# A change to a kernel

A Trainium2 kernel in raw Bass. Each change is traced through the code before it is run; then its result is given, and at the end why.

## The inputs

The reference program's inputs, by name, type and shape:

~~~text
dense_ctx: float32 [512, 16]
ids: int32 [512, 26]
tbl_0: float32 [1000, 32]
tbl_1: float32 [125000, 32]
tbl_2: float32 [12500, 32]
tbl_3: float32 [125000, 32]
tbl_4: float32 [1250, 32]
tbl_5: float32 [125000, 32]
tbl_6: float32 [12500, 32]
tbl_7: float32 [1250, 32]
tbl_8: float32 [125000, 32]
tbl_9: float32 [1000, 32]
tbl_10: float32 [125000, 32]
tbl_11: float32 [12500, 32]
tbl_12: float32 [1000, 32]
tbl_13: float32 [125000, 32]
tbl_14: float32 [1250, 32]
tbl_15: float32 [1000, 32]
tbl_16: float32 [125000, 32]
tbl_17: float32 [12500, 32]
tbl_18: float32 [1000, 32]
tbl_19: float32 [12500, 32]
tbl_20: float32 [1000, 32]
tbl_21: float32 [1000, 32]
tbl_22: float32 [1250, 32]
tbl_23: float32 [1000, 32]
tbl_24: float32 [1000, 32]
tbl_25: float32 [1000, 32]
W_top1: float32 [272, 512]
b_top1: float32 [512]
W_top2: float32 [512, 256]
b_top2: float32 [256]
W_top3: float32 [256, 1]
L0_rec_W1: float32 [128, 26, 26]
L0_rec_b1: float32 [128]
L0_rec_W2: float32 [128, 128, 26]
L0_rec_b2: float32 [128]
~~~

## The kernel

This version passes the check below.

~~~python
import concourse.bass as bass
from concourse import mybir
from concourse.alu_op_type import AluOpType as ALU
from contextlib import ExitStack
FIELDS, K, BATCH, HID = 26, 32, 512, 128
CHUNK = 128
CHUNKS = BATCH // CHUNK
QUADS = 4
GROUPS = CHUNK // QUADS
STARTS, SIZES = (0, 8, 17), (8, 9, 9)
D, E, F = 0, 1, 2
PARTS = (E, F, D)
ND, NE, NF = SIZES
TRI = [n * (n + 1) // 2 for n in SIZES]
ROWS_AT = (0, TRI[0], TRI[0] + TRI[1])
ONE = sum(TRI)
NY = ONE + 1
NEF = NE * NF
NX = NEF + NE + NF
CY = FIELDS + 1
CX = ND + 1
PCOLS = NY + NX
CROSS = 225
RCOLS = NY + CROSS
YB, XB = 4, 8
U1, U2 = 512, 256
def shift_row(part, s):
    return ROWS_AT[part] + sum(SIZES[part] - t for t in range(s))
def tower_kernel(nc, dense_t, ids, tables, w_top1, b_top1, w_top2, b_top2, w_top3, w1, b1, w2t, b2, out):
    f32, i32 = mybir.dt.float32, mybir.dt.int32
    ACT = mybir.ActivationFunctionType
    assert NY <= 128 and NX <= 128 and NEF + ND * (NE + NF) == CROSS == NE * (ND + NF) + NF * ND
    with ExitStack() as ctx:
        def sb(name, shape, dt=f32):
            return ctx.enter_context(nc.sbuf_tensor(name, shape, dt))
        def sem(name):
            return ctx.enter_context(nc.semaphore(name))
        def view(t, offset, dims, at=0, parts=128):
            row = 1
            for n in t.shape[1:]:
                row *= n
            return bass.AP(t, at * row + offset, [[row, parts]] + [list(d) for d in dims])
        ids_all = sb("ids_all", [128, CHUNKS, FIELDS], i32)
        ids_now = sb("ids_now", [128, FIELDS], i32)
        rows = sb("rows", [128, FIELDS, K])
        emb = sb("emb", [128, GROUPS, FIELDS])
        blk = sb("blk", [128, GROUPS, QUADS, CY])
        prod = sb("prod", [128, GROUPS, PCOLS])
        t_y = sb("t_y", [NY, CY, CHUNK])
        t_x = sb("t_x", [NX, CX, CHUNK])
        w1_raw = sb("w1_raw", [128, FIELDS, FIELDS])
        wq = sb("wq", [128, FIELDS, FIELDS])
        w2 = sb("w2", [128, FIELDS, HID])
        wq_y = sb("wq_y", [128, NY])
        wq_cross = sb("wq_cross", [128, 3, CROSS])
        wq_x = sb("wq_x", [128, CX, NX])
        r = sb("r", [128, FIELDS, RCOLS])
        v_y = sb("v_y", [NY, FIELDS, HID])
        v_x = sb("v_x", [NEF, ND, HID])
        u_y = sb("u_y", [NY, HID])
        u_x = sb("u_x", [NX, CX, HID])
        ident = sb("ident", [128, 128])
        b2_col = sb("b2_col", [128, 1])
        kb2 = sb("kb2", [128, 1])
        z = sb("z", [128, 2, CHUNK])
        dense = sb("dense", [16, BATCH])
        wt1 = sb("wt1", [128, 2, U1])
        wt1d = sb("wt1d", [16, U1])
        bt1 = sb("bt1", [128, U1 // 128])
        wt2 = sb("wt2", [128, U1 // 128, U2])
        bt2 = sb("bt2", [128, U2 // 128])
        wt3 = sb("wt3", [128, U2 // 128])
        h1 = sb("h1", [128, U1 // 128, CHUNK])
        h2 = sb("h2", [128, U2 // 128, CHUNK])
        y = sb("y", [1, BATCH])
        bank = [ctx.enter_context(nc.psum_tensor(f"bank{n}", [128, 512], f32)) for n in range(8)]
        ps_y, ps_x = bank[0:2], bank[2:4]
        ps_z = bank[4:6]
        ps_h1, ps_h2 = bank[6], bank[7]
        ps_out = ps_h2[:, U2:U2 + CHUNK]
        ids_loaded, w1_loaded, w2_loaded, b1_loaded = sem("ids_loaded"), sem("w1_loaded"), sem("w2_loaded"), sem("b1_loaded")
        mlp_loaded, b2_loaded = sem("mlp_loaded"), sem("b2_loaded")
        ids_copied = sem("ids_copied")
        rows_in = [sem(f"rows_in{p}") for p in range(3)]
        rows_used = [sem(f"rows_used{p}") for p in range(3)]
        blk_copied = sem("blk_copied")
        presets = sem("presets")
        ident_ready = sem("ident_ready")
        dve_done = sem("dve_done")
        wq_ready = sem("wq_ready")
        cross_mm, cross_out = sem("cross_mm"), sem("cross_out")
        cross_added = sem("cross_added")
        turned, turned_out = sem("turned"), sem("turned_out")
        kb2_ready = sem("kb2_ready")
        prod_ready = sem("prod_ready")
        y_mm, x_mm = sem("y_mm"), sem("x_mm")
        y_out, x_out = sem("y_out"), sem("x_out")
        z2_mm, z1_mm, z2_out, z1_out = sem("z2_mm"), sem("z1_mm"), sem("z2_out"), sem("z1_out")
        h1_mm, h1_out, h2_mm, h2_out = sem("h1_mm"), sem("h1_out"), sem("h2_mm"), sem("h2_out")
        out_mm, out_out, stored = sem("out_mm"), sem("out_out"), sem("stored")
        NYB, NXB = GROUPS // YB, GROUPS // XB
        TURN_U = [("uy", 0, 1)] + [("ux", n, min(4, CX - n)) for n in range(0, CX, 4)]
        TURN_V = [("vx", n, 4) for n in range(0, ND, 4)] + [("vy", n, min(4, FIELDS - n)) for n in range(0, FIELDS, 4)]
        U1T, U2T = U1 // 128, U2 // 128
        CROSS_BANKS = 6
        block = ctx.enter_context(nc.Block())
        @block.sync
        def _(sp):
            sp.dma_start(ids_all[:, :, :], ids.rearrange("(c p) f -> p c f", p=CHUNK)).then_inc(ids_loaded, 16)
            sp.dma_start(w1_raw[:, :, :], w1).then_inc(w1_loaded, 16)
            half = FIELDS // 2
            sp.dma_start(w2[:, 0:half, :], w2t[:, 0:half, :]).then_inc(w2_loaded, 16)
            sp.dma_start(w2[:, half:, :], w2t[:, half:, :]).then_inc(w2_loaded, 16)
            sp.dma_start(wt1[:, :, :], w_top1[0:2 * HID, :].rearrange("(t p) n -> p t n", p=128)).then_inc(mlp_loaded, 16)
            sp.dma_start(wt1d[:, :], w_top1[2 * HID:, :]).then_inc(mlp_loaded, 16)
            sp.dma_start(dense[:, :], dense_t).then_inc(mlp_loaded, 16)
            sp.dma_start(wt2[:, :, :], w_top2.rearrange("(t p) n -> p t n", p=128)).then_inc(mlp_loaded, 16)
            sp.dma_start(bt1[:, :], b_top1).then_inc(mlp_loaded, 16)
            sp.dma_start(bt2[:, :], b_top2).then_inc(mlp_loaded, 16)
            sp.dma_start(wt3[:, :], w_top3).then_inc(mlp_loaded, 16)
            sp.wait_ge(out_out, CHUNKS)
            sp.dma_start(out, y[:, :]).then_inc(stored, 16)
            sp.wait_ge(stored, 16)
        MLP_LOADS = 7 * 16
        @block.gpsimd
        def _(pool):
            pool.memset(ident[:, :], 0.0).then_inc(ident_ready, 1)
            pool.wait_ge(ident_ready, 1)
            pool.affine_select(out=ident[:, :], in_=ident[:, :], compare_op=ALU.not_equal, fill=1.0, base=0,
                               pattern=[[-1, 128]], channel_multiplier=1).then_inc(ident_ready, 1)
            pool.wait_ge(ids_loaded, 16)
            def gather(c, first):
                for n, p in enumerate(PARTS):
                    at, size = STARTS[p], SIZES[p]
                    if not first:
                        pool.wait_ge(rows_used[p], c)
                    pool.tensor_copy(ids_now[:, at:at + size], ids_all[:, c, at:at + size]).then_inc(ids_copied, 1)
                    pool.wait_ge(ids_copied, 3 * c + n + 1)
                    pool.nop(nofuse=True)
                    for f in range(at, at + size):
                        pool.indirect_dma_start(
                            rows[:, f, :], None, tables[f],
                            bass.IndirectOffsetOnAxis(ap=ids_now[:, f:f + 1], axis=0)).then_inc(rows_in[p], 16)
            gather(0, True)
            with pool.Fori(1, CHUNKS) as c:
                gather(c, False)
        def diagonal(part, s):
            return view(wq, STARTS[part] * (FIELDS + 1) + s, [(FIELDS + 1, SIZES[part] - s)])
        @block.vector
        def _(dve):
            steps = [0]
            def settle(instruction):
                steps[0] += 1
                instruction.then_inc(dve_done, 1)
                dve.wait_ge(dve_done, steps[0])
            dve.memset(wq_x[:, :, :], 0.0)
            settle(dve.memset(blk[:, :, :, :], 0.0))
            for q in range(QUADS):
                dve.memset(blk[32 * q:32 * q + 32, :, q, 0:1], 1.0)
            dve.memset(prod[:, :, ONE:ONE + 1], 1.0).then_inc(presets, 1)
            dve.wait_ge(w1_loaded, 16)
            settle(dve.tensor_tensor(wq[:, :, :], w1_raw[:, :, :], w1_raw[:, :, :].rearrange("p a b -> p b a"), ALU.add))
            settle(dve.tensor_copy(view(wq, 0, [(FIELDS + 1, FIELDS)]), view(w1_raw, 0, [(FIELDS + 1, FIELDS)])))
            d0, e0, f0 = STARTS
            for p in range(3):
                for s in range(SIZES[p]):
                    at = shift_row(p, s)
                    dve.tensor_copy(wq_y[:, at:at + SIZES[p] - s], diagonal(p, s))
            def block_of(out_t, offset, a0, na, c0, nc_):
                step = nc_
                if isinstance(offset, tuple):
                    offset, step = offset
                return dve.tensor_copy(view(out_t, offset, [(step, na), (1, nc_)]), wq[:, a0:a0 + na, c0:c0 + nc_])
            block_of(wq_cross, 0, e0, NE, f0, NF)
            block_of(wq_cross, NEF, d0, ND, e0, NE + NF)
            block_of(wq_cross, (CROSS, ND + NF), e0, NE, d0, ND)
            block_of(wq_cross, (CROSS + ND, ND + NF), e0, NE, f0, NF)
            block_of(wq_cross, CROSS + NE * (ND + NF), f0, NF, d0, ND)
            block_of(wq_cross, 2 * CROSS, f0, NF, d0, ND + NE)
            block_of(wq_cross, 2 * CROSS + NF * (ND + NE), e0, NE, d0, ND).then_inc(wq_ready, 1)
            block_of(wq_x, 0, e0, NE, f0, NF)
            dve.tensor_copy(view(wq_x, NX + NEF, [(NX, ND), (1, NE + NF)]),
                            wq[:, e0:, 0:ND].rearrange("p i j -> p j i")).then_inc(wq_ready, 1)
            def products(c, first):
                for p in PARTS:
                    at, size = STARTS[p], SIZES[p]
                    dve.wait_ge(rows_in[p], 16 * size * (c + 1))
                    if not first:
                        dve.wait_ge(blk_copied, 3 * c)
                    dve.transpose(emb[:, :, at:at + size].rearrange("p g f -> p f g"),
                                  rows[:, at:at + size, :]).then_inc(rows_used[p], 1)
                    dve.wait_ge(rows_used[p], c + 1)
                    if p == PARTS[0] and not first:
                        dve.wait_ge(x_mm, NXB * c)
                    for s in range(size):
                        row = shift_row(p, s)
                        last = dve.tensor_tensor(prod[:, :, row:row + size - s], emb[:, :, at:at + size - s],
                                                 emb[:, :, at + s:at + size], ALU.mult)
                    if p == F:
                        one_f = [(FIELDS, GROUPS), (0, NE), (1, NF)]
                        e_one = [(FIELDS, GROUPS), (1, NE), (0, NF)]
                        dve.tensor_tensor(view(prod, NY, [(PCOLS, GROUPS), (NF, NE), (1, NF)]),
                                          view(emb, e0, e_one), view(emb, f0, one_f), ALU.mult)
                        dve.tensor_copy(prod[:, :, NY + NEF:], emb[:, :, e0:])
                last.then_inc(prod_ready, 1)
            products(0, True)
            dve.wait_ge(cross_out, FIELDS)
            other, single = NY, NY + NEF
            wide = ND + NE
            def add_cross(which):
                for s in range(which, ND):
                    rows_at = shift_row(D, s)
                    dst = view(r, e0 * RCOLS + rows_at, [(1, ND - s), (RCOLS, NE + NF)])
                    src = single + ((s * RCOLS) if which == 0 else s * (NE + NF))
                    dve.tensor_tensor(dst, dst, view(r, src, [(RCOLS + NE + NF, ND - s), (1, NE + NF)]), ALU.add)
                for p, o in ((E, F), (F, E)):
                    for s in range(which, SIZES[p]):
                        rows_at = shift_row(p, s)
                        src = STARTS[p] * RCOLS + other + ((s * RCOLS) if which == 0 else s * wide)
                        for c0, n, slot in ((0, ND, 0), (STARTS[o], SIZES[o], ND)):
                            dst = view(r, c0 * RCOLS + rows_at, [(1, SIZES[p] - s), (RCOLS, n)])
                            dve.tensor_tensor(dst, dst, view(r, src + slot, [(RCOLS + wide, SIZES[p] - s), (1, n)]), ALU.add)
                dst = view(r, NY, [(NF, NE), (1, NF), (RCOLS, ND)])
                tail = NY + NE * wide
                if which == 0:
                    src = view(r, f0 * RCOLS + tail, [(ND, NE), (RCOLS, NF), (1, ND)])
                else:
                    src = view(r, e0 * RCOLS + tail, [(RCOLS, NE), (ND, NF), (1, ND)])
                return dve.tensor_tensor(dst, dst, src, ALU.add)
            settle(add_cross(0))
            add_cross(1).then_inc(cross_added, 1)
            with dve.Fori(1, CHUNKS) as c:
                products(c, False)
        @block.scalar
        def _(act):
            act.dma_start(wq_y[:, ONE:ONE + 1], b1).then_inc(b1_loaded, 16)
            act.dma_start(b2_col[:, :], b2).then_inc(b2_loaded, 16)
            act.wait_ge(b2_loaded, 16)
            act.activation(kb2[:, :], b2_col[:, :], ACT.Copy, scale=float(K)).then_inc(kb2_ready, 1)
            act.wait_ge(kb2_ready, 1)
            for c in range(FIELDS):
                act.wait_ge(cross_mm, c + 1)
                act.activation(r[:, c, :], bank[c % CROSS_BANKS][:, 0:RCOLS], ACT.Copy).then_inc(cross_out, 1)
            def turn_out(turns, first):
                for n, (what, c0, m) in enumerate(turns):
                    dst = {"uy": u_y, "ux": u_x, "vx": v_x, "vy": v_y}[what]
                    src = bank[(first + n) % 8]
                    act.wait_ge(turned, first + n + 1)
                    if what == "uy":
                        ins = act.activation(u_y[:, :], src[0:NY, 0:HID], ACT.Copy)
                    else:
                        ins = act.activation(dst[:, c0:c0 + m, :].rearrange("p c h -> p (c h)"),
                                             src[0:dst.shape[0], 0:m * HID], ACT.Copy)
                    ins.then_inc(turned_out, 1)
            def blk_copy(c, first):
                for n, p in enumerate(PARTS):
                    at, size = STARTS[p], SIZES[p]
                    act.wait_ge(rows_used[p], c + 1)
                    if n == 0 and not first:
                        act.wait_ge(x_mm, NXB * c)
                    for q in range(QUADS):
                        ins = act.activation(blk[32 * q:32 * q + 32, :, q, 1 + at:1 + at + size],
                                             emb[32 * q:32 * q + 32, :, at:at + size], ACT.Copy)
                    ins.then_inc(blk_copied, 1)
            def t_out(c):
                for n in range(NYB):
                    act.wait_ge(y_mm, NYB * c + n + 1)
                    act.activation(
                        view(t_y, n * YB, [(32, QUADS), (CHUNK, CY), (1, YB)], parts=NY),
                        view(ps_y[n % 2], 0, [(CY, QUADS), (1, CY), (QUADS * CY, YB)], parts=NY),
                        ACT.Copy).then_inc(y_out, 1)
                    if n % 2 == 1:
                        m = n // 2
                        act.wait_ge(x_mm, NXB * c + m + 1)
                        act.activation(
                            view(t_x, m * XB, [(32, QUADS), (CHUNK, CX), (1, XB)], parts=NX),
                            view(ps_x[m % 2], 0, [(CX, QUADS), (1, CX), (QUADS * CX, XB)], parts=NX),
                            ACT.Copy).then_inc(x_out, 1)
            def z_out(c, which, mm, done, bias):
                act.wait_ge(mm, c + 1)
                if bias is None:
                    act.activation(z[:, which, :], ps_z[which][:, 0:CHUNK], ACT.Copy).then_inc(done, 1)
                else:
                    act.activation(z[:, which, :], ps_z[which][:, 0:CHUNK], ACT.Identity, bias=bias).then_inc(done, 1)
            def h1_relu(c):
                act.wait_ge(h1_mm, c + 1)
                for t in range(U1T):
                    ins = act.activation(h1[:, t, :], ps_h1[:, t * CHUNK:(t + 1) * CHUNK], ACT.Relu, bias=bt1[:, t:t + 1])
                ins.then_inc(h1_out, 1)
            def h2_relu(c):
                act.wait_ge(h2_mm, c + 1)
                for t in range(U2T):
                    ins = act.activation(h2[:, t, :], ps_h2[:, t * CHUNK:(t + 1) * CHUNK], ACT.Relu, bias=bt2[:, t:t + 1])
                ins.then_inc(h2_out, 1)
            def out_copy(c):
                act.wait_ge(out_mm, c + 1)
                act.activation(y[0:1, bass.ts(c, CHUNK)], ps_out[0:1, :], ACT.Copy).then_inc(out_out, 1)
            def chunk(c, first, last):
                t_out(c)
                if not first:
                    h1_relu(c - 1)
                if not last:
                    blk_copy(c + 1, False)
                if first:
                    turn_out(TURN_V, len(TURN_U))
                z_out(c, 1, z2_mm, z2_out, kb2[:, 0:1])
                if not first:
                    h2_relu(c - 1)
                z_out(c, 0, z1_mm, z1_out, None)
                if not first:
                    out_copy(c - 1)
            act.wait_ge(presets, 1)
            blk_copy(0, True)
            turn_out(TURN_U, 0)
            act.wait_ge(mlp_loaded, MLP_LOADS)
            chunk(0, True, False)
            with act.Fori(1, CHUNKS - 1) as c:
                chunk(c, False, False)
            chunk(CHUNKS - 1, False, True)
            h1_relu(CHUNKS - 1)
            h2_relu(CHUNKS - 1)
            out_copy(CHUNKS - 1)
        @block.tensor
        def _(pe):
            part_of = [p for p in range(3) for _ in range(SIZES[p])]
            pe.wait_ge(wq_ready, 1)
            pe.wait_ge(w2_loaded, 32)
            pe.wait_ge(b1_loaded, 16)
            for c in range(FIELDS):
                if c >= CROSS_BANKS:
                    pe.wait_ge(cross_out, c - CROSS_BANKS + 1)
                ps = bank[c % CROSS_BANKS]
                pe.matmul(ps[:, 0:NY], w2[:, c, :], wq_y[:, :], start=True, stop=True)
                pe.matmul(ps[:, NY:RCOLS], w2[:, c, :], wq_cross[:, part_of[c], :], start=True, stop=True).then_inc(cross_mm, 1)
            def turn(turns, first):
                for n, (what, c0, m) in enumerate(turns):
                    if first + n >= 8:
                        pe.wait_ge(turned_out, first + n - 7)
                    ps = bank[(first + n) % 8]
                    for j in range(m):
                        src = {"uy": wq_y[:, :], "ux": wq_x[:, min(c0 + j, CX - 1), :],
                               "vx": r[:, c0 + j, NY:NY + NEF], "vy": r[:, c0 + j, 0:NY]}[what]
                        ins = pe.transpose(ps[0:src.shape[1], j * HID:(j + 1) * HID], src, ident[:, :])
                    ins.then_inc(turned, 1)
            def t_matmuls(c, first):
                pe.wait_ge(prod_ready, c + 1)
                pe.wait_ge(blk_copied, 3 * (c + 1))
                for n in range(NYB):
                    if not first or n >= 2:
                        pe.wait_ge(y_out, NYB * c + n - 1)
                    for j in range(YB):
                        g = n * YB + j
                        ins = pe.matmul(ps_y[n % 2][0:NY, j * QUADS * CY:(j + 1) * QUADS * CY], prod[:, g, 0:NY],
                                        blk[:, g, :, :].rearrange("p q c -> p (q c)"), start=True, stop=True)
                    ins.then_inc(y_mm, 1)
                    if n % 2 == 1:
                        m = n // 2
                        if not first or m >= 2:
                            pe.wait_ge(x_out, NXB * c + m - 1)
                        for j in range(XB):
                            g = m * XB + j
                            ins = pe.matmul(ps_x[m % 2][0:NX, j * QUADS * CX:(j + 1) * QUADS * CX], prod[:, g, NY:],
                                            blk[:, g, :, 0:CX], start=True, stop=True)
                        ins.then_inc(x_mm, 1)
            def z2_matmuls(c, first):
                pe.wait_ge(y_out, NYB * (c + 1))
                pe.wait_ge(x_out, NXB * (c + 1))
                if not first:
                    pe.wait_ge(z2_out, c)
                for j in range(ND):
                    pe.matmul(ps_z[1][:, 0:CHUNK], v_x[:, j, :], t_x[0:NEF, 1 + j, :], start=(j == 0), stop=False)
                for j in range(FIELDS):
                    ins = pe.matmul(ps_z[1][:, 0:CHUNK], v_y[:, j, :], t_y[:, 1 + j, :], start=False, stop=(j == FIELDS - 1))
                ins.then_inc(z2_mm, 1)
            def z1_matmuls(c, first):
                if not first:
                    pe.wait_ge(z1_out, c)
                pe.matmul(ps_z[0][:, 0:CHUNK], u_y[:, :], t_y[:, 0, :], start=True, stop=False)
                for j in range(CX):
                    ins = pe.matmul(ps_z[0][:, 0:CHUNK], u_x[:, j, :], t_x[:, j, :], start=False, stop=(j == CX - 1))
                ins.then_inc(z1_mm, 1)
            def mlp1(c):
                pe.wait_ge(z1_out, c + 1)
                pe.wait_ge(z2_out, c + 1)
                for t in range(U1T):
                    ps = ps_h1[:, t * CHUNK:(t + 1) * CHUNK]
                    pe.matmul(ps, wt1d[:, t * 128:(t + 1) * 128], dense[:, bass.ts(c, CHUNK)], start=True, stop=False)
                    for k in range(2):
                        ins = pe.matmul(ps, wt1[:, k, t * 128:(t + 1) * 128], z[:, k, :], start=False, stop=(k == 1))
                ins.then_inc(h1_mm, 1)
            def mlp2(c):
                pe.wait_ge(h1_out, c + 1)
                for t in range(U2T):
                    for k in range(U1T):
                        ins = pe.matmul(ps_h2[:, t * CHUNK:(t + 1) * CHUNK], wt2[:, k, t * 128:(t + 1) * 128],
                                        h1[:, k, :], start=(k == 0), stop=(k == U1T - 1))
                ins.then_inc(h2_mm, 1)
            def mlp3(c):
                pe.wait_ge(h2_out, c + 1)
                for k in range(U2T):
                    ins = pe.matmul(ps_out[0:1, :], wt3[:, k:k + 1], h2[:, k, :], start=(k == 0), stop=(k == U2T - 1))
                ins.then_inc(out_mm, 1)
            def chunk(c):
                t_matmuls(c, False)
                mlp1(c - 1)
                z2_matmuls(c, False)
                mlp2(c - 1)
                z1_matmuls(c, False)
                mlp3(c - 1)
            pe.wait_ge(cross_out, FIELDS)
            pe.wait_ge(ident_ready, 2)
            pe.wait_ge(wq_ready, 2)
            turn(TURN_U, 0)
            pe.wait_ge(turned_out, len(TURN_U))
            t_matmuls(0, True)
            pe.wait_ge(cross_added, 1)
            pe.wait_ge(y_out, NYB)
            pe.wait_ge(x_out, NXB)
            turn(TURN_V, len(TURN_U))
            pe.wait_ge(turned_out, len(TURN_U) + len(TURN_V))
            pe.wait_ge(mlp_loaded, MLP_LOADS)
            z2_matmuls(0, True)
            z1_matmuls(0, True)
            with pe.Fori(1, CHUNKS) as c:
                chunk(c)
            mlp1(CHUNKS - 1)
            mlp2(CHUNKS - 1)
            mlp3(CHUNKS - 1)
def kernel(**inputs):
    import numpy as np
    import concourse.bacc as bacc
    from concourse.bass_utils import run_bass_kernel_spmd
    nc = bacc.Bacc("TRN2", target_bir_lowering=False, num_devices=1)
    laid_out = {
        "dense_t": np.ascontiguousarray(np.transpose(inputs["dense_ctx"])),
        "ids": np.ascontiguousarray(inputs["ids"]),
        "w_top1": np.ascontiguousarray(inputs["W_top1"]),
        "b_top1": np.ascontiguousarray(np.transpose(np.reshape(inputs["b_top1"], (4, 128)))),
        "w_top2": np.ascontiguousarray(inputs["W_top2"]),
        "b_top2": np.ascontiguousarray(np.transpose(np.reshape(inputs["b_top2"], (2, 128)))),
        "w_top3": np.ascontiguousarray(np.transpose(np.reshape(inputs["W_top3"], (2, 128)))),
        "w1": np.ascontiguousarray(inputs["L0_rec_W1"]),
        "b1": np.ascontiguousarray(np.reshape(inputs["L0_rec_b1"], (128, 1))),
        "w2t": np.ascontiguousarray(np.transpose(inputs["L0_rec_W2"], (1, 2, 0))),
        "b2": np.ascontiguousarray(np.reshape(inputs["L0_rec_b2"], (128, 1))),
    }
    for f in range(FIELDS):
        laid_out[f"tbl_{f}"] = np.ascontiguousarray(inputs[f"tbl_{f}"])
    dram = {name: nc.dram_tensor(name, a.shape, mybir.dt.from_np(a.dtype), kind="ExternalInput").ap()
            for name, a in laid_out.items()}
    out = nc.dram_tensor("scores", (1, BATCH), mybir.dt.float32, kind="ExternalOutput").ap()
    tower_kernel(nc, dram["dense_t"], dram["ids"], [dram[f"tbl_{f}"] for f in range(FIELDS)],
                 dram["w_top1"], dram["b_top1"], dram["w_top2"], dram["b_top2"], dram["w_top3"],
                 dram["w1"], dram["b1"], dram["w2t"], dram["b2"], out)
    result = run_bass_kernel_spmd(nc, [laid_out], core_ids=[0])
    return np.reshape(result.results[0]["scores"], (BATCH, 1))
~~~

## The check

Each version is built for the chip and then run in the instruction-level simulator with its race detector on. The run must end, and the outputs must be finite and agree with the reference within bounds. A version can fail by a data race, a semaphore race, a deadlock, NaN or inf, wrong values, a read of memory that it has not written, or a refusal by the build. The simulator fills memory that was never written with NaN and refuses most reads of bytes that still belong to an earlier tile. The race detector takes semaphore waits and drains, with what follows from them, as order. Queue order serves between TensorE's matmuls and transposes, except in the row-tile case below; on another engine it does not order a compute instruction's write after an earlier compute instruction's read, whatever the distance. It also counts as data races, when nothing orders them, two engines on one PSUM bank and 32-partition quadrant, reads included; two matmuls from different row tiles of one tiling mode into one bank and quadrant; and two Pool instructions in which different Q7 cores both read or both write the same 16 partitions, the cores being counted from each operand's start partition. A wait on an engine's compute instruction covers its earlier compute instructions. Most reads of SBUF or PSUM bytes last written under another tensor's name are refused, padding included.

## Change 1, to the kernel above

~~~diff
--- before.py
+++ after.py
@@ -20,6 +20,7 @@
 CY = FIELDS + 1
 CX = ND + 1
 PCOLS = NY + NX
+MROWS = ND * (NE + NF) // 2
 CROSS = 225
 RCOLS = NY + CROSS
 YB, XB = 4, 8
@@ -41,7 +42,6 @@
                 row *= n
             return bass.AP(t, at * row + offset, [[row, parts]] + [list(d) for d in dims])
         ids_all = sb("ids_all", [128, CHUNKS, FIELDS], i32)
-        ids_now = sb("ids_now", [128, FIELDS], i32)
         rows = sb("rows", [128, FIELDS, K])
         emb = sb("emb", [128, GROUPS, FIELDS])
         blk = sb("blk", [128, GROUPS, QUADS, CY])
@@ -53,12 +53,13 @@
         w2 = sb("w2", [128, FIELDS, HID])
         wq_y = sb("wq_y", [128, NY])
         wq_cross = sb("wq_cross", [128, 3, CROSS])
-        wq_x = sb("wq_x", [128, CX, NX])
         r = sb("r", [128, FIELDS, RCOLS])
         v_y = sb("v_y", [NY, FIELDS, HID])
         v_x = sb("v_x", [NEF, ND, HID])
         u_y = sb("u_y", [NY, HID])
-        u_x = sb("u_x", [NX, CX, HID])
+        u_x = sb("u_x", [NEF, HID])
+        u_m = sb("u_m", [MROWS, 2, HID])
+        m_x = sb("m_x", [MROWS, 2, CHUNK])
         ident = sb("ident", [128, 128])
         b2_col = sb("b2_col", [128, 1])
         kb2 = sb("kb2", [128, 1])
@@ -76,14 +77,12 @@
         bank = [ctx.enter_context(nc.psum_tensor(f"bank{n}", [128, 512], f32)) for n in range(8)]
         ps_y, ps_x = bank[0:2], bank[2:4]
         ps_z = bank[4:6]
-        ps_h1, ps_h2 = bank[6], bank[7]
-        ps_out = ps_h2[:, U2:U2 + CHUNK]
+        ps_h1 = (bank[6], bank[7], bank[4], bank[5])
+        ps_h2, ps_out = (bank[6], bank[7]), bank[4]
         ids_loaded, w1_loaded, w2_loaded, b1_loaded = sem("ids_loaded"), sem("w1_loaded"), sem("w2_loaded"), sem("b1_loaded")
         mlp_loaded, b2_loaded = sem("mlp_loaded"), sem("b2_loaded")
-        ids_copied = sem("ids_copied")
         rows_in = [sem(f"rows_in{p}") for p in range(3)]
         rows_used = [sem(f"rows_used{p}") for p in range(3)]
-        blk_copied = sem("blk_copied")
         presets = sem("presets")
         ident_ready = sem("ident_ready")
         dve_done = sem("dve_done")
@@ -92,14 +91,16 @@
         cross_added = sem("cross_added")
         turned, turned_out = sem("turned"), sem("turned_out")
         kb2_ready = sem("kb2_ready")
+        pairs_ready = sem("pairs_ready")
         prod_ready = sem("prod_ready")
         y_mm, x_mm = sem("y_mm"), sem("x_mm")
         y_out, x_out = sem("y_out"), sem("x_out")
         z2_mm, z1_mm, z2_out, z1_out = sem("z2_mm"), sem("z1_mm"), sem("z2_out"), sem("z1_out")
+        m_moved = sem("m_moved")
         h1_mm, h1_out, h2_mm, h2_out = sem("h1_mm"), sem("h1_out"), sem("h2_mm"), sem("h2_out")
         out_mm, out_out, stored = sem("out_mm"), sem("out_out"), sem("stored")
         NYB, NXB = GROUPS // YB, GROUPS // XB
-        TURN_U = [("uy", 0, 1)] + [("ux", n, min(4, CX - n)) for n in range(0, CX, 4)]
+        TURN_U = [("uy", 0, 1), ("ux", 0, 1), ("um", 0, 2)]
         TURN_V = [("vx", n, 4) for n in range(0, ND, 4)] + [("vy", n, min(4, FIELDS - n)) for n in range(0, FIELDS, 4)]
         U1T, U2T = U1 // 128, U2 // 128
         CROSS_BANKS = 6
@@ -118,6 +119,17 @@
             sp.dma_start(bt1[:, :], b_top1).then_inc(mlp_loaded, 16)
             sp.dma_start(bt2[:, :], b_top2).then_inc(mlp_loaded, 16)
             sp.dma_start(wt3[:, :], w_top3).then_inc(mlp_loaded, 16)
+            def move_m(c, first):
+                sp.wait_ge(x_out, NXB * (c + 1))
+                if not first:
+                    sp.wait_ge(z1_mm, c)
+                for n in range(2):
+                    for j in range(ND // 2):
+                        sp.dma_start(m_x[j * (NE + NF):(j + 1) * (NE + NF), n, :],
+                                     t_x[NEF:, 1 + n * ND // 2 + j, :]).then_inc(m_moved, 16)
+            move_m(0, True)
+            with sp.Fori(1, CHUNKS) as c:
+                move_m(c, False)
             sp.wait_ge(out_out, CHUNKS)
             sp.dma_start(out, y[:, :]).then_inc(stored, 16)
             sp.wait_ge(stored, 16)
@@ -129,21 +141,14 @@
             pool.affine_select(out=ident[:, :], in_=ident[:, :], compare_op=ALU.not_equal, fill=1.0, base=0,
                                pattern=[[-1, 128]], channel_multiplier=1).then_inc(ident_ready, 1)
             pool.wait_ge(ids_loaded, 16)
-            def gather(c, first):
-                for n, p in enumerate(PARTS):
-                    at, size = STARTS[p], SIZES[p]
-                    if not first:
+            for c in range(CHUNKS):
+                for p in PARTS:
+                    if c > 0:
                         pool.wait_ge(rows_used[p], c)
-                    pool.tensor_copy(ids_now[:, at:at + size], ids_all[:, c, at:at + size]).then_inc(ids_copied, 1)
-                    pool.wait_ge(ids_copied, 3 * c + n + 1)
-                    pool.nop(nofuse=True)
-                    for f in range(at, at + size):
+                    for f in range(STARTS[p], STARTS[p] + SIZES[p]):
                         pool.indirect_dma_start(
                             rows[:, f, :], None, tables[f],
-                            bass.IndirectOffsetOnAxis(ap=ids_now[:, f:f + 1], axis=0)).then_inc(rows_in[p], 16)
-            gather(0, True)
-            with pool.Fori(1, CHUNKS) as c:
-                gather(c, False)
+                            bass.IndirectOffsetOnAxis(ap=ids_all[:, c, f:f + 1], axis=0)).then_inc(rows_in[p], 16)
         def diagonal(part, s):
             return view(wq, STARTS[part] * (FIELDS + 1) + s, [(FIELDS + 1, SIZES[part] - s)])
         @block.vector
@@ -153,11 +158,6 @@
                 steps[0] += 1
                 instruction.then_inc(dve_done, 1)
                 dve.wait_ge(dve_done, steps[0])
-            dve.memset(wq_x[:, :, :], 0.0)
-            settle(dve.memset(blk[:, :, :, :], 0.0))
-            for q in range(QUADS):
-                dve.memset(blk[32 * q:32 * q + 32, :, q, 0:1], 1.0)
-            dve.memset(prod[:, :, ONE:ONE + 1], 1.0).then_inc(presets, 1)
             dve.wait_ge(w1_loaded, 16)
             settle(dve.tensor_tensor(wq[:, :, :], w1_raw[:, :, :], w1_raw[:, :, :].rearrange("p a b -> p b a"), ALU.add))
             settle(dve.tensor_copy(view(wq, 0, [(FIELDS + 1, FIELDS)]), view(w1_raw, 0, [(FIELDS + 1, FIELDS)])))
@@ -178,20 +178,22 @@
             block_of(wq_cross, CROSS + NE * (ND + NF), f0, NF, d0, ND)
             block_of(wq_cross, 2 * CROSS, f0, NF, d0, ND + NE)
             block_of(wq_cross, 2 * CROSS + NF * (ND + NE), e0, NE, d0, ND).then_inc(wq_ready, 1)
-            block_of(wq_x, 0, e0, NE, f0, NF)
-            dve.tensor_copy(view(wq_x, NX + NEF, [(NX, ND), (1, NE + NF)]),
-                            wq[:, e0:, 0:ND].rearrange("p i j -> p j i")).then_inc(wq_ready, 1)
+            settle(dve.memset(blk[:, :, :, :], 0.0))
+            for q in range(QUADS):
+                dve.memset(blk[32 * q:32 * q + 32, :, q, 0:1], 1.0)
+            dve.memset(prod[:, :, ONE:ONE + 1], 1.0).then_inc(presets, 1)
             def products(c, first):
                 for p in PARTS:
                     at, size = STARTS[p], SIZES[p]
                     dve.wait_ge(rows_in[p], 16 * size * (c + 1))
-                    if not first:
-                        dve.wait_ge(blk_copied, 3 * c)
                     dve.transpose(emb[:, :, at:at + size].rearrange("p g f -> p f g"),
                                   rows[:, at:at + size, :]).then_inc(rows_used[p], 1)
                     dve.wait_ge(rows_used[p], c + 1)
                     if p == PARTS[0] and not first:
                         dve.wait_ge(x_mm, NXB * c)
+                    for q in range(QUADS):
+                        dve.tensor_copy(blk[32 * q:32 * q + 32, :, q, 1 + at:1 + at + size],
+                                        emb[32 * q:32 * q + 32, :, at:at + size])
                     for s in range(size):
                         row = shift_row(p, s)
                         last = dve.tensor_tensor(prod[:, :, row:row + size - s], emb[:, :, at:at + size - s],
@@ -201,7 +203,8 @@
                         e_one = [(FIELDS, GROUPS), (1, NE), (0, NF)]
                         dve.tensor_tensor(view(prod, NY, [(PCOLS, GROUPS), (NF, NE), (1, NF)]),
                                           view(emb, e0, e_one), view(emb, f0, one_f), ALU.mult)
-                        dve.tensor_copy(prod[:, :, NY + NEF:], emb[:, :, e0:])
+                        last = dve.tensor_copy(prod[:, :, NY + NEF:], emb[:, :, e0:])
+                        last.then_inc(pairs_ready, 1)
                 last.then_inc(prod_ready, 1)
             products(0, True)
             dve.wait_ge(cross_out, FIELDS)
@@ -213,13 +216,15 @@
                     dst = view(r, e0 * RCOLS + rows_at, [(1, ND - s), (RCOLS, NE + NF)])
                     src = single + ((s * RCOLS) if which == 0 else s * (NE + NF))
                     dve.tensor_tensor(dst, dst, view(r, src, [(RCOLS + NE + NF, ND - s), (1, NE + NF)]), ALU.add)
-                for p, o in ((E, F), (F, E)):
-                    for s in range(which, SIZES[p]):
-                        rows_at = shift_row(p, s)
-                        src = STARTS[p] * RCOLS + other + ((s * RCOLS) if which == 0 else s * wide)
-                        for c0, n, slot in ((0, ND, 0), (STARTS[o], SIZES[o], ND)):
-                            dst = view(r, c0 * RCOLS + rows_at, [(1, SIZES[p] - s), (RCOLS, n)])
-                            dve.tensor_tensor(dst, dst, view(r, src + slot, [(RCOLS + wide, SIZES[p] - s), (1, n)]), ALU.add)
+                part_row = ROWS_AT[F] - ROWS_AT[E]
+                part_src = NE * RCOLS
+                for s in range(which, NE):
+                    rows_at, n = shift_row(E, s), NE - s
+                    src = e0 * RCOLS + other + ((s * RCOLS) if which == 0 else s * wide)
+                    dst = view(r, rows_at, [(part_row, 2), (1, n), (RCOLS, ND)])
+                    dve.tensor_tensor(dst, dst, view(r, src, [(part_src, 2), (RCOLS + wide, n), (1, ND)]), ALU.add)
+                    dst = view(r, f0 * RCOLS + rows_at, [(part_row - part_src, 2), (1, n), (RCOLS, NE)])
+                    dve.tensor_tensor(dst, dst, view(r, src + ND, [(part_src, 2), (RCOLS + wide, n), (1, NE)]), ALU.add)
                 dst = view(r, NY, [(NF, NE), (1, NF), (RCOLS, ND)])
                 tail = NY + NE * wide
                 if which == 0:
@@ -238,32 +243,21 @@
             act.wait_ge(b2_loaded, 16)
             act.activation(kb2[:, :], b2_col[:, :], ACT.Copy, scale=float(K)).then_inc(kb2_ready, 1)
             act.wait_ge(kb2_ready, 1)
-            for c in range(FIELDS):
-                act.wait_ge(cross_mm, c + 1)
-                act.activation(r[:, c, :], bank[c % CROSS_BANKS][:, 0:RCOLS], ACT.Copy).then_inc(cross_out, 1)
             def turn_out(turns, first):
                 for n, (what, c0, m) in enumerate(turns):
-                    dst = {"uy": u_y, "ux": u_x, "vx": v_x, "vy": v_y}[what]
+                    dst = {"uy": u_y, "ux": u_x, "um": u_m, "vx": v_x, "vy": v_y}[what]
                     src = bank[(first + n) % 8]
                     act.wait_ge(turned, first + n + 1)
-                    if what == "uy":
-                        ins = act.activation(u_y[:, :], src[0:NY, 0:HID], ACT.Copy)
+                    if what in ("uy", "ux"):
+                        ins = act.activation(dst[:, :], src[0:dst.shape[0], 0:HID], ACT.Copy)
                     else:
                         ins = act.activation(dst[:, c0:c0 + m, :].rearrange("p c h -> p (c h)"),
                                              src[0:dst.shape[0], 0:m * HID], ACT.Copy)
                     ins.then_inc(turned_out, 1)
-            def blk_copy(c, first):
-                for n, p in enumerate(PARTS):
-                    at, size = STARTS[p], SIZES[p]
-                    act.wait_ge(rows_used[p], c + 1)
-                    if n == 0 and not first:
-                        act.wait_ge(x_mm, NXB * c)
-                    for q in range(QUADS):
-                        ins = act.activation(blk[32 * q:32 * q + 32, :, q, 1 + at:1 + at + size],
-                                             emb[32 * q:32 * q + 32, :, at:at + size], ACT.Copy)
-                    ins.then_inc(blk_copied, 1)
-            def t_out(c):
+            def t_out(c, between=None):
                 for n in range(NYB):
+                    if between:
+                        between(c - 1, n)
                     act.wait_ge(y_mm, NYB * c + n + 1)
                     act.activation(
                         view(t_y, n * YB, [(32, QUADS), (CHUNK, CY), (1, YB)], parts=NY),
@@ -282,44 +276,36 @@
                     act.activation(z[:, which, :], ps_z[which][:, 0:CHUNK], ACT.Copy).then_inc(done, 1)
                 else:
                     act.activation(z[:, which, :], ps_z[which][:, 0:CHUNK], ACT.Identity, bias=bias).then_inc(done, 1)
-            def h1_relu(c):
-                act.wait_ge(h1_mm, c + 1)
-                for t in range(U1T):
-                    ins = act.activation(h1[:, t, :], ps_h1[:, t * CHUNK:(t + 1) * CHUNK], ACT.Relu, bias=bt1[:, t:t + 1])
-                ins.then_inc(h1_out, 1)
-            def h2_relu(c):
-                act.wait_ge(h2_mm, c + 1)
-                for t in range(U2T):
-                    ins = act.activation(h2[:, t, :], ps_h2[:, t * CHUNK:(t + 1) * CHUNK], ACT.Relu, bias=bt2[:, t:t + 1])
-                ins.then_inc(h2_out, 1)
+            def relu(c, tiles, mm, done, dst, src, bias):
+                for t in range(tiles):
+                    act.wait_ge(mm, tiles * c + t + 1)
+                    act.activation(dst[:, t, :], src[t][:, 0:CHUNK], ACT.Relu,
+                                   bias=bias[:, t:t + 1]).then_inc(done, 1)
             def out_copy(c):
                 act.wait_ge(out_mm, c + 1)
-                act.activation(y[0:1, bass.ts(c, CHUNK)], ps_out[0:1, :], ACT.Copy).then_inc(out_out, 1)
-            def chunk(c, first, last):
-                t_out(c)
-                if not first:
-                    h1_relu(c - 1)
-                if not last:
-                    blk_copy(c + 1, False)
-                if first:
-                    turn_out(TURN_V, len(TURN_U))
+                act.activation(y[0:1, bass.ts(c, CHUNK)], ps_out[0:1, 0:CHUNK], ACT.Copy).then_inc(out_out, 1)
+            def perceptron(c, step):
+                if step == 0:
+                    relu(c, U1T, h1_mm, h1_out, h1, ps_h1, bt1)
+                if step == 3:
+                    relu(c, U2T, h2_mm, h2_out, h2, ps_h2, bt2)
+                if step == 5:
+                    out_copy(c)
+            for c in range(FIELDS):
+                act.wait_ge(cross_mm, c + 1)
+                act.activation(r[:, c, :], bank[c % CROSS_BANKS][:, 0:RCOLS], ACT.Copy).then_inc(cross_out, 1)
+            turn_out(TURN_U, 0)
+            t_out(0)
+            turn_out(TURN_V, len(TURN_U))
+            act.wait_ge(mlp_loaded, MLP_LOADS)
+            z_out(0, 1, z2_mm, z2_out, kb2[:, 0:1])
+            z_out(0, 0, z1_mm, z1_out, None)
+            with act.Fori(1, CHUNKS) as c:
+                t_out(c, perceptron)
                 z_out(c, 1, z2_mm, z2_out, kb2[:, 0:1])
-                if not first:
-                    h2_relu(c - 1)
                 z_out(c, 0, z1_mm, z1_out, None)
-                if not first:
-                    out_copy(c - 1)
-            act.wait_ge(presets, 1)
-            blk_copy(0, True)
-            turn_out(TURN_U, 0)
-            act.wait_ge(mlp_loaded, MLP_LOADS)
-            chunk(0, True, False)
-            with act.Fori(1, CHUNKS - 1) as c:
-                chunk(c, False, False)
-            chunk(CHUNKS - 1, False, True)
-            h1_relu(CHUNKS - 1)
-            h2_relu(CHUNKS - 1)
-            out_copy(CHUNKS - 1)
+            for step in range(NYB):
+                perceptron(CHUNKS - 1, step)
         @block.tensor
         def _(pe):
             part_of = [p for p in range(3) for _ in range(SIZES[p])]
@@ -338,14 +324,21 @@
                         pe.wait_ge(turned_out, first + n - 7)
                     ps = bank[(first + n) % 8]
                     for j in range(m):
-                        src = {"uy": wq_y[:, :], "ux": wq_x[:, min(c0 + j, CX - 1), :],
-                               "vx": r[:, c0 + j, NY:NY + NEF], "vy": r[:, c0 + j, 0:NY]}[what]
+                        if what == "uy":
+                            src = wq_y[:, :]
+                        elif what == "ux":
+                            src = wq_cross[:, D, 0:NEF]
+                        elif what == "um":
+                            src = wq_cross[:, D, NEF + j * MROWS:NEF + (j + 1) * MROWS]
+                        else:
+                            src = r[:, c0 + j, 0:NY] if what == "vy" else r[:, c0 + j, NY:NY + NEF]
                         ins = pe.transpose(ps[0:src.shape[1], j * HID:(j + 1) * HID], src, ident[:, :])
                     ins.then_inc(turned, 1)
-            def t_matmuls(c, first):
+            def t_matmuls(c, first, between=None):
                 pe.wait_ge(prod_ready, c + 1)
-                pe.wait_ge(blk_copied, 3 * (c + 1))
                 for n in range(NYB):
+                    if between:
+                        between(c - 1, n)
                     if not first or n >= 2:
                         pe.wait_ge(y_out, NYB * c + n - 1)
                     for j in range(YB):
@@ -364,52 +357,52 @@
                         ins.then_inc(x_mm, 1)
             def z2_matmuls(c, first):
                 pe.wait_ge(y_out, NYB * (c + 1))
-                pe.wait_ge(x_out, NXB * (c + 1))
                 if not first:
                     pe.wait_ge(z2_out, c)
+                for j in range(FIELDS):
+                    pe.matmul(ps_z[1][:, 0:CHUNK], v_y[:, j, :], t_y[:, 1 + j, :], start=(j == 0), stop=False)
+                pe.wait_ge(x_out, NXB * (c + 1))
                 for j in range(ND):
-                    pe.matmul(ps_z[1][:, 0:CHUNK], v_x[:, j, :], t_x[0:NEF, 1 + j, :], start=(j == 0), stop=False)
-                for j in range(FIELDS):
-                    ins = pe.matmul(ps_z[1][:, 0:CHUNK], v_y[:, j, :], t_y[:, 1 + j, :], start=False, stop=(j == FIELDS - 1))
+                    ins = pe.matmul(ps_z[1][:, 0:CHUNK], v_x[:, j, :], t_x[0:NEF, 1 + j, :], start=False, stop=(j == ND - 1))
                 ins.then_inc(z2_mm, 1)
             def z1_matmuls(c, first):
                 if not first:
-                    pe.wait_ge(z1_out, c)
+                    pe.wait_ge(out_out, c)
                 pe.matmul(ps_z[0][:, 0:CHUNK], u_y[:, :], t_y[:, 0, :], start=True, stop=False)
-                for j in range(CX):
-                    ins = pe.matmul(ps_z[0][:, 0:CHUNK], u_x[:, j, :], t_x[:, j, :], start=False, stop=(j == CX - 1))
+                pe.matmul(ps_z[0][:, 0:CHUNK], u_x[:, :], t_x[0:NEF, 0, :], start=False, stop=False)
+                pe.wait_ge(m_moved, 16 * ND * (c + 1))
+                for j in range(2):
+                    ins = pe.matmul(ps_z[0][:, 0:CHUNK], u_m[:, j, :], m_x[:, j, :], start=False, stop=(j == 1))
                 ins.then_inc(z1_mm, 1)
             def mlp1(c):
-                pe.wait_ge(z1_out, c + 1)
                 pe.wait_ge(z2_out, c + 1)
                 for t in range(U1T):
-                    ps = ps_h1[:, t * CHUNK:(t + 1) * CHUNK]
+                    ps = ps_h1[t][:, 0:CHUNK]
                     pe.matmul(ps, wt1d[:, t * 128:(t + 1) * 128], dense[:, bass.ts(c, CHUNK)], start=True, stop=False)
-                    for k in range(2):
-                        ins = pe.matmul(ps, wt1[:, k, t * 128:(t + 1) * 128], z[:, k, :], start=False, stop=(k == 1))
-                ins.then_inc(h1_mm, 1)
+                    pe.matmul(ps, wt1[:, 1, t * 128:(t + 1) * 128], z[:, 1, :], start=False, stop=False)
+                    if t == 0:
+                        pe.wait_ge(z1_out, c + 1)
+                    pe.matmul(ps, wt1[:, 0, t * 128:(t + 1) * 128], z[:, 0, :], start=False, stop=True).then_inc(h1_mm, 1)
             def mlp2(c):
-                pe.wait_ge(h1_out, c + 1)
                 for t in range(U2T):
                     for k in range(U1T):
-                        ins = pe.matmul(ps_h2[:, t * CHUNK:(t + 1) * CHUNK], wt2[:, k, t * 128:(t + 1) * 128],
+                        if t == 0:
+                            pe.wait_ge(h1_out, U1T * c + k + 1)
+                        ins = pe.matmul(ps_h2[t][:, 0:CHUNK], wt2[:, k, t * 128:(t + 1) * 128],
                                         h1[:, k, :], start=(k == 0), stop=(k == U1T - 1))
-                ins.then_inc(h2_mm, 1)
+                    ins.then_inc(h2_mm, 1)
             def mlp3(c):
-                pe.wait_ge(h2_out, c + 1)
                 for k in range(U2T):
-                    ins = pe.matmul(ps_out[0:1, :], wt3[:, k:k + 1], h2[:, k, :], start=(k == 0), stop=(k == U2T - 1))
+                    pe.wait_ge(h2_out, U2T * c + k + 1)
+                    ins = pe.matmul(ps_out[0:1, 0:CHUNK], wt3[:, k:k + 1], h2[:, k, :], start=(k == 0), stop=(k == U2T - 1))
                 ins.then_inc(out_mm, 1)
-            def chunk(c):
-                t_matmuls(c, False)
-                mlp1(c - 1)
-                z2_matmuls(c, False)
-                mlp2(c - 1)
-                z1_matmuls(c, False)
-                mlp3(c - 1)
+            def perceptron(c, step):
+                if step == 1:
+                    mlp2(c)
+                if step == 4:
+                    mlp3(c)
             pe.wait_ge(cross_out, FIELDS)
             pe.wait_ge(ident_ready, 2)
-            pe.wait_ge(wq_ready, 2)
             turn(TURN_U, 0)
             pe.wait_ge(turned_out, len(TURN_U))
             t_matmuls(0, True)
@@ -422,7 +415,11 @@
             z2_matmuls(0, True)
             z1_matmuls(0, True)
             with pe.Fori(1, CHUNKS) as c:
-                chunk(c)
+                pe.wait_ge(pairs_ready, c + 1)
+                mlp1(c - 1)
+                t_matmuls(c, False, perceptron)
+                z2_matmuls(c, False)
+                z1_matmuls(c, False)
             mlp1(CHUNKS - 1)
             mlp2(CHUNKS - 1)
             mlp3(CHUNKS - 1)
~~~

### Trace

1. The diff in order.
- `MROWS` = 8*18//2 = 72.
- `ids_now` and `wq_x` go. `u_x` becomes [81, 128]. `u_m` [72, 2, 128] and `m_x` [72, 2, 128] are new.
- `ps_h1` becomes banks 6, 7, 4, 5; `ps_h2` banks 6, 7; `ps_out` bank 4.
- Semaphores `ids_copied`, `blk_copied` go; `pairs_ready`, `m_moved` come. `TURN_U` has 3 entries.
- SP gains `move_m`, 8 DMAs a chunk from `t_x` to `m_x`.
- Pool gathers are unrolled, with offsets straight from `ids_all`.
- DVE: presets move later, `blk` copies come to DVE, E and F are merged in `add_cross`.
- ACT: `blk_copy` goes; perceptron steps run inside `t_out`.
- PE: new `turn` sources, z2 order swapped, z1 uses `u_x` and `u_m`, mlp steps are interleaved.

2. Constants: TRI 36, 45, 45, so ONE = 126, NY = 127, NEF = 81, NX = 99, RCOLS = 352, NYB = 8, NXB = 4. SBUF shrinks, since `u_x` falls from 9*128 to 128 words and `wq_x` is gone.

3. Pool. `ids_all[:, c, f:f+1]` has a Python `c` and one id per partition. `pool.wait_ge(ids_loaded, 16)` precedes it. `rows` for chunk c is overwritten after `rows_used[p]` >= c, which the transposes increment. `rows_in[p]` is awaited at 16*size*(c+1), exactly all issued so far, so no partial count can stand in.

4. DVE `emb`. With `blk_copied` gone, does anything order the transpose's write after earlier DVE reads? E's columns are last read in the F branch of chunk c-1 (pair products, single copy). The D transpose then follows, with `dve.wait_ge(rows_used[p], c + 1)`, which covers those reads before chunk c's E transpose. F's readers are covered the same way. D's own readers, the new `blk` copies included, precede chunk c's E transpose, whose wait covers them before D is rewritten. ACT no longer reads `emb`.

5. DVE `blk` and `prod`. The copies write 32 partitions starting at 0, 32, 64, 96 from the same partitions of `emb`, after the transpose's wait. The overwrite follows `dve.wait_ge(x_mm, NXB * c)`; x_mm = 4c comes from the last x matmul of chunk c-1, after all its y matmuls. The zero memset is settled before these writes, and the ones in column 0 are disjoint from columns 1 up. PE waits `prod_ready` >= c+1, incremented by D's last product and covering copies and presets. So the lost `presets` wait on ACT had only `blk_copy` to guard. `last` is set by the F branch for `pairs_ready`, then reassigned in D: one increment each per chunk.

6. Merged `add_cross`. F's rows lie 45 after E's, and F's source field is 9 later: `part_src` = 3168. The first destination covers rows_at and rows_at+45 in fields 0..7, as before. The second starts at field 17 and steps 45-3168 = -3123: for s = 0, 17*352+36-3123 = 2897 = 8*352+81, which is field e0 at F's rows. Correct pairing, inside the tensor. Source slots `src + ND` match for both since NE = NF. Is a negative step legal? The Trainium skill reports a VectorE read stepping backwards behaving as written, with steps in a 16-bit field; a backward write is not listed there. Three free dims were already used by the `dst` at NY. Destinations have columns below 127 and sources above 127, so no instruction reads what another writes, and each position is written once per `which`, with `settle` between the two.

7. `turn` sources. `wq_cross[:, D]` holds E×F in 0..80, then d-major 8×18. `um` j takes 81+72j for 72 columns: d = 4j..4j+3. All is ready at `wq_ready` 1, since that increment sits on the last `wq_cross` block. The dropped wait for 2 belonged to `wq_x`. Outputs are 72×256 in bank 2, and `u_m` rearranges to 256 columns. `m_x[j*18.., n]` takes `t_x[81:99, 1+4n+j]`, d = 4n+j, matching `u_m`. The old `wq_x` was zero elsewhere, and `wq` is symmetric, so the z1 sum is the same.

8. `m_x` ordering. SP waits `x_out` >= 4(c+1), so ACT's `t_x` is written. For c >= 1 it waits `z1_mm` >= c, so the previous reads of `m_x` are finished. PE waits 128(c+1), all eight DMAs of every chunk so far; the next chunk's DMAs need z1_mm, issued after that wait, so the count is unambiguous. Can ACT overwrite `t_x` while DMAs read? `t_out(c+1)` waits y_mm and x_mm from matmuls after PE's `m_moved` wait. Closed. 4*18 = 72 rows by 2 halves are all filled.

9. TURN_V starts at index 3, bank 3, with 9 entries, last index 11. From index 8 it waits turned_out >= index-7; banks 0 to 3 are freed by the y_out 8 and x_out 4 waits, and 4, 5 by cross_out. z2 follows turned_out >= 12.

10. PSUM, loop c = 1. mlp1(0): bank 6, then 7, then 4 (z1_out >= 1 awaited at t = 0), then 5 (z2_out >= 1). mlp2(0) at n = 1: bank 6 after h1_out >= 1, when ACT has left it; bank 7 after h1_out >= 4. mlp3(0) at n = 4: bank 4, whose h1 reader is finished. z2(1): bank 5, h1 t = 3 read by then. z1(1): bank 4 after `out_out` >= 1, the copy of chunk 0. At c = 2, mlp1(1) rewrites bank 6 after mlp3(0) waited h2_out >= 2. The tail mlp1(3), mlp2(3), mlp3(3) waits z2_out 4, z1_out 4, h1_out 13..16, h2_out 7, 8; ACT's final steps 0 and 3 provide the h1_out and h2_out counts, and `z_out` in the last trip of its loop the other two.

11. SBUF reuse. `z` is rewritten after z2_mm or z1_mm of chunk c, which PE issues after mlp1(c-1). `h1` follows h1_mm, after mlp2(c-1) on PE; `h2` follows h2_mm, after mlp3(c-1). TensorE queue order is stated to hold.

12. Accumulation. z2 starts on v_y j = 0 and stops on the last v_x; z1 starts on `u_y`. Only one group is open per bank. Contractions of 81, 72 and 127 all use the full row tile. The 16-row `wt1d` beside K = 128 makes a different tiling mode, not two row tiles of one mode.

13. Deadlock at c = 1. ACT n = 0 serves h1 before y_mm 9; PE n = 1 needs h1_out, given. ACT n = 3 needs h2_mm, produced at PE n = 1. PE n = 3 needs y_out 10, from ACT n = 0, 1. PE n = 4 needs h2_out, after ACT n = 2, whose y_mm 11 is out. ACT n = 5 needs out_mm from PE n = 4. z1(1) needs out_out 1 and m_moved 256; SP needs x_out 8 and z1_mm 1. `pairs_ready` >= 2 needs x_mm 4, already made. No cycle; c = 3 repeats this.

14. Weighing: no fault was found. The riskiest new access is the DMA read of `t_x` against ACT's next write, closed by `pe.wait_ge(m_moved, 16 * ND * (c + 1))`. Residual doubt lies in the negative-step write being accepted by the builder. The forecast is a pass.

Verdict before the run: it passes the check (chance of passing: 83 in 100).

### Result

The version passed the check.

## Why change 1 passed

A near version failed with a data race:

~~~text
PsumBankConflict: PSUM bank conflict (core 0): Activation READ(bank6) and the earlier PE WRITE(bank6) both use PSUM bank 6, partitions 0-31, and nothing orders them: the earlier instruction is PE instruction #204 and engine Activation is only synchronized with PE instructions through #195.
Prior Instruction I-1138 :  PE Matmult out=[dt.float32@bank6_set+384:[[512, 128], [1, 128]]] in=[dt.float32@z_set:[[256, 128], [1, 128]], dt.float32@wt1_set+384:[[1024, 128], [1, 128]]] start_tensor_calc=False stop_tensor_calc=True tile_size=(128, 128) tile_position=(0, 0)  update:S[h1_mm]++1
[cut]
~~~

From that version to this one (the hunks that bear on the fault; 3 others are left out):

~~~diff
--- before.py
+++ after.py
@@ -78,6 +78,6 @@
         ps_y, ps_x = bank[0:2], bank[2:4]
         ps_z = bank[4:6]
-        ps_h1, ps_h2 = bank[6], bank[7]
-        ps_out = ps_h2[:, U2:U2 + CHUNK]
+        ps_h1 = (bank[6], bank[7], bank[4], bank[5])
+        ps_h2, ps_out = (bank[6], bank[7]), bank[4]
         ids_loaded, w1_loaded, w2_loaded, b1_loaded = sem("ids_loaded"), sem("w1_loaded"), sem("w2_loaded"), sem("b1_loaded")
         mlp_loaded, b2_loaded = sem("mlp_loaded"), sem("b2_loaded")
@@ -280,9 +280,9 @@
                 for t in range(tiles):
                     act.wait_ge(mm, tiles * c + t + 1)
-                    act.activation(dst[:, t, :], src[:, t * CHUNK:(t + 1) * CHUNK], ACT.Relu,
+                    act.activation(dst[:, t, :], src[t][:, 0:CHUNK], ACT.Relu,
                                    bias=bias[:, t:t + 1]).then_inc(done, 1)
             def out_copy(c):
                 act.wait_ge(out_mm, c + 1)
-                act.activation(y[0:1, bass.ts(c, CHUNK)], ps_out[0:1, :], ACT.Copy).then_inc(out_out, 1)
+                act.activation(y[0:1, bass.ts(c, CHUNK)], ps_out[0:1, 0:CHUNK], ACT.Copy).then_inc(out_out, 1)
             def perceptron(c, step):
                 if step == 0:
@@ -376,9 +376,8 @@
                 ins.then_inc(z1_mm, 1)
             def mlp1(c):
+                pe.wait_ge(z2_out, c + 1)
                 for t in range(U1T):
-                    ps = ps_h1[:, t * CHUNK:(t + 1) * CHUNK]
+                    ps = ps_h1[t][:, 0:CHUNK]
                     pe.matmul(ps, wt1d[:, t * 128:(t + 1) * 128], dense[:, bass.ts(c, CHUNK)], start=True, stop=False)
-                    if t == 0:
-                        pe.wait_ge(z2_out, c + 1)
                     pe.matmul(ps, wt1[:, 1, t * 128:(t + 1) * 128], z[:, 1, :], start=False, stop=False)
                     if t == 0:
~~~

The easiest place to break is the first perceptron layer. `relu` now waits per tile, `act.wait_ge(mm, tiles * c + t + 1)`, and each tile of `mlp1` ends in its own `.then_inc(h1_mm, 1)`. ACT may therefore read tile t while PE still writes later tiles. What keeps this right is `ps_h1 = (bank[6], bank[7], bank[4], bank[5])`, with `src[t][:, 0:CHUNK]`: each tile has its own bank.

The near version kept all four tiles in bank 6 at different columns. Its message names an Activation read of bank 6, ordered only through PE #195, against PE #204, which writes `bank6_set+384`, the fourth tile. At three matmuls a tile, #195 is likely the first tile's last matmul, so the read is likely of the first tile.

The deciding rule is in the check's text and in the message: two engines on one bank and 32-partition quadrant need an order, even at disjoint columns. The Trainium skill's PSUM page gives the same rule, with `PSUM_COLLISION` measured on trn2. The starting kernel used one bank safely because `h1_mm` rose once, after all its tiles. Banks 4 and 5 are freed for tiles 2 and 3 by the waits on `z1_out` and `z2_out` in `mlp1`. The chip itself was not run.

The trace in hindsight. The forecast was right. Step 10 decided it by walking the tiles through banks 6, 7, 4 and 5 with their waits, though it never said that per-tile reads overlap later tiles' writes, and step 14 chose the DMA read of `t_x` as riskiest. Step 6 is false in "Destinations have columns below 127": the destination at `NY` covers columns 127 to 207 of fields 0 to 7; sources in those fields begin at column 208, so its conclusion stands. Its "sources above 127" is also off by one, since the sources at `other` in the fields of E and F begin at column 127 itself. Step 12's words on the tiling mode of the 16-row `wt1d` rest on a guess, since no printed line gives that tile size. The pass settles the doubt whether the builder takes the negative step of -3123; its behaviour on a chip was not run.

To carry over. When a single semaphore increment after several PSUM tiles becomes one increment per tile, check that the tiles lie in different banks or quadrants, because the reader of one tile can now meet the writer of the next.
